# A change to a kernel

A Trainium2 kernel in raw Bass. Each change is traced through the code before it is run; then its result is given, and at the end why.

## The inputs

From the reference program:

~~~python
kernel_name = 'mk_macaron_d1_jaxref_r4_b155b3'
~~~

The reference program's inputs, by name, type and shape:

~~~text
L0_attn_x: float32 [4, 2048, 256]
L0_attn_Wq: float32 [256, 256]
L0_attn_Wk: float32 [256, 256]
L0_attn_Wv: float32 [256, 256]
L0_attn_Wr: float32 [256, 64]
L0_attn_Wo: float32 [256, 256]
L0_ffn_gate_w: float32 [8, 256]
L0_ffn_w1: float32 [8, 256, 256]
L0_ffn_w2: float32 [8, 256, 256]
~~~

## The kernel

This version passes the check below. Parts that the changes do not touch are left out, as marked.

~~~python
import concourse.bass as bass
from concourse import mybir
from contextlib import ExitStack
import numpy as np
F32 = mybir.dt.float32
BF16 = mybir.dt.bfloat16
I32 = mybir.dt.int32
ALU = mybir.AluOpType
ACT = mybir.ActivationFunctionType
AX = mybir.AxisListType
P = 128
D = 256
DK = D // P
LN_EPS = 1e-5
class Chain:
    def __init__(self, eng, sem):
        self.eng, self.sem, self.base, self.n = eng, sem, 0, 0
    def __call__(self, ins):
        self.add(ins)
        self.wait()
    def add(self, ins):
        ins.then_inc(self.sem, 1)
        self.n += 1
    def wait(self):
        self.eng.wait_ge(self.sem, self.base + self.n)
    def at(self, start, i, per):
        self.base, self.n = start + i * per, 0
    def after(self, start, count, per):
        assert self.n == per, (self.n, per)
        self.base, self.n = start + count * per, 0
def identity(pool, chain, tile, n=P):
    chain(pool.memset(tile, 0.0))
    chain(pool.affine_select(out=tile, in_=tile, compare_op=ALU.not_equal, fill=1.0,
                             base=0, pattern=[[-1, n]], channel_multiplier=1))
def build_ffn(nc, name, src, dst, residual, gate_w, w1, w2, table):
    N = src.shape[0]
    T = N // P
    NE, F, _ = w1.shape
    FK = F // P
    CAP = -(-N // NE)
    J = CAP // P
    SLOT_LO = 32
    SLOT_HI = CAP // SLOT_LO
    ROW = table.shape[1]
    GT = 4
    G = T // GT
    XB = 6
    SB = 3
    EARLY = 6
    ZW = P - NE
    LANES = P // NE
    KEYS = N // LANES
# ... lines 53 to 61 stand in the diff
        def sem(n):
            return ctx.enter_context(nc.semaphore(f"{name}_{n}"))
        pair = [ctx.enter_context(nc.psum_tensor(f"{name}_pair{i}", [P, 2, 512], F32)) for i in range(2)]
        bank = [ctx.enter_context(nc.psum_tensor(f"{name}_bank{i}", [P, 512], F32)) for i in range(4)]
        ident = sb("ident", [P, P])
        minus_b = sb("minus_b", [P, P], BF16)
        ones = sb("ones", [P, P], BF16)
        ones_f = sb("ones_f", [P, P])
        before = sb("before", [P, P], BF16)
        lanes = sb("lanes", [P, P], BF16)
        count_i = sb("count_i", [P, T], I32)
        count_b = sb("count_b", [P, T], BF16)
        digits = sb("digits", [P, SLOT_LO, 2], BF16)
        part_i = sb("part_i", [P, 1], I32)
        part = sb("part", [P, 1])
        restart = sb("restart", [P, NE * T], BF16)
# ... lines 78 to 80 left out
        xn = sb("xn", [P, T * D])
# ... lines 82 to 85 left out
        rstd = [sb(f"rstd{q}", [P, GT]) for q in range(SB)]
        shift = [sb(f"shift{q}", [P, GT]) for q in range(SB)]
        logitG = sb("logitG", [P, GT * P])
        prob = sb("prob", [P, NE, T])
        work = sb("work", [P, NE, T])
        ahead = sb("ahead", [P, NE, NE, T], BF16)
        part_sum = [sb(f"part_sum{q}", [P, NE, T]) for q in range(TH)]
        order = sb("order", [P, NE, T])
# ... lines 94 to 103 stand in the diff
        through = sb("through", [P, 2, NE * T])
        total = sb("total", [P, 2, NE], BF16)
        need = sb("need", [P, NE])
        keep = sb("keep", [P, NE, T], BF16)
        place = sb("place", [P, NE, T], mybir.dt.int16)
        hi = sb("hi", [P, NE, T], mybir.dt.int16)
        lo = sb("lo", [P, NE, T], mybir.dt.int16)
        def words(tile, at, n, rows):
            return tile[:, at:at + n].rearrange("p (a b) -> p a b", a=rows)
        def pairs(tile, at, n):
            return tile[:, at:at + n].bitcast(BF16).rearrange("p (t d i) -> p t d i", t=T // 2, i=2)
        PK = SLOT_LO * T // 2
        pick_hi = [pairs(front, 3 * q * PK, PK) for q in range(2)]
        pick_lo = [pairs(front, 3 * q * PK + PK, 2 * PK) for q in range(2)]
        pick_p = [a[:, :, 0:SLOT_LO, :] for a in pick_lo]
        pick_t = [a[:, :, SLOT_LO:, :] for a in pick_lo]
# ... lines 120 to 126 left out
        xeT = words(xn, used, DK * CAP, DK)
        hT = words(xn, used + DK * CAP, FK * CAP, FK)
        tile_of = sb("tile_of", [SLOT_HI, SLOT_LO])
        idx_hi = sb("idx_hi", [SLOT_HI, NE, SLOT_LO], I32)
# ... lines 131 to 134 left out
        w2T = [sb(f"w2T{q}", [P, FK, D]) for q in range(2)]
        slot_score = [sb(f"slot_score{q}", [P, J]) for q in range(2)]
        consts_ready = sem("consts_ready")
        pool_step = sem("pool_step")
        dve_step = sem("dve_step")
        gate_loaded = sem("gate_loaded")
        act_stage = sem("act_stage")
        dve_stage = sem("dve_stage")
# ... lines 143 to 148 stand in the diff
        xn_act = sem("xn_act")
        xn_dve = sem("xn_dve")
        rows_stored = sem("rows_stored")
        turns_ps = sem("turns_ps")
        xnT_ready = sem("xnT_ready")
        logits_ps = sem("logits_ps")
        ahead_ready = sem("ahead_ready")
        part_ready = sem("part_ready")
        weighed_ps = sem("weighed_ps")
        order_moved = sem("order_moved")
        to_sum = sem("to_sum")
        summed_ps = sem("summed_ps")
# ... lines 161 to 172 left out
        slot_score_ready = sem("slot_score_ready")
# ... lines 174 to 178 left out
        idx_ps_bank = bank[0]
        def over_t(a):
            return a.unsqueeze(2).to_broadcast([P, NE, T])
        def over_e(a, n=NE):
            return a.unsqueeze(1).to_broadcast([P, n, T])
        def by_e(a):
            return a.rearrange("p (e t) -> p e t", e=NE)
        def flat(a):
            return a.rearrange("p e t -> p (e t)")
        with nc.Block() as block:
            @block.sync
            def _(sp):
# ... lines 191 to 206 left out
                sp.wait_ge(dve_stage, ORDER_READY)
                for e in range(1, NE, 2):
                    sp.dma_start(key[e * LANES:(e + 1) * LANES, :].rearrange("g (a t) -> g a t", t=T),
                                 order[:, e, :]).then_inc(order_moved, 16)
                sp.wait_ge(dve_stage, SCORE_READY)
# ... lines 212 to 232 left out
            def _(pool):
# ... lines 234 to 236 left out
                ch(pool.iota(count_i[:, :], [[1, T]], base=0, channel_multiplier=0))
                ch(pool.iota(part_i[:, :], [[0, 1]], base=0, channel_multiplier=1))
                pool.tensor_copy(part[:, :], part_i[:, :]).then_inc(consts_ready, 1)
                ch(pool.tensor_copy(count_b[:, :], count_i[:, :]))
                ch(pool.memset(minus_b[:, :], 0.0))
                ch(pool.affine_select(out=minus_b[:, :], in_=minus_b[:, :], compare_op=ALU.not_equal, fill=-1.0,
                                      base=0, pattern=[[-1, P]], channel_multiplier=1))
                ch(pool.memset(before[:, :], 1.0))
                ch(pool.affine_select(out=before[:, :], in_=before[:, :], compare_op=ALU.is_gt, fill=0.0,
                                      base=0, pattern=[[1, P]], channel_multiplier=-1))
                lanes_e = lanes[:, :].rearrange("p (e g) -> p e g", g=LANES)
                ch(pool.memset(lanes[:, :], 1.0))
                ch(pool.affine_select(out=lanes_e, in_=lanes_e, compare_op=ALU.is_ge, fill=0.0,
# ... lines 250 to 255 stand in the diff
                ch(pool.memset(restart[:, :], 1.0))
                ch(pool.memset(by_e(restart[:, :])[:, :, 0:1], 0.0))
                pool.tensor_copy(digits[:, :, :], count_b[:, 0:SLOT_LO].unsqueeze(2).to_broadcast([P, SLOT_LO, 2])
                                 ).then_inc(consts_ready, 1)
                def gather(e):
                    if e >= 2:
                        pool.wait_ge(turned_ps, (e - 1) * 3)
                        pool.wait_ge(slot_score_ready, e * 2 - 2)
# ... lines 264 to 287 left out
            def _(act):
                act.wait_ge(turns_ps, 1)
                act.activation(gateZ[:, :, ZW:ZW + NE], bank[1][:, 0:DK * NE].rearrange("p (k e) -> p k e", k=DK),
                               ACT.Copy).then_inc(act_stage, 1)
# ... lines 292 to 294 left out
                def normalise(g):
                    act.wait_ge(rstd_ready, g + 1)
                    for t in range(1, GT):
                        last = act.activation(xnG[g][:, t, :], xin[g % XB][:, t, :], ACT.Identity,
                                              bias=shift[g % SB][:, t:t + 1], scale=rstd[g % SB][:, t:t + 1])
                    last.then_inc(xn_act, 1)
# ... lines 301 to 312 left out
                turn(G - 1)
                act.wait_ge(logits_ps, G)
                act.activation(logitG[:, :], bank[0][:, :], ACT.Copy).then_inc(act_stage, 1)
                act.activation(std[0][:, :], var[0][:, :], ACT.Exp)
                act.wait_ge(dve_stage, SHIFTED)
                act.activation(prob[:, :, :], work[:, :, :], ACT.Exp).then_inc(act_stage, 1)
                act.activation(std[1][:, :], var[1][:, :], ACT.Gelu)
                act.wait_ge(dve_stage, ORDER_READY)
# ... lines 321 to 326 stand in the diff
                    act.wait_ge(turned_ps, e * 3 + 1)
                    if e >= 2:
                        act.wait_ge(y_ps, e * J - J)
                    act.activation(w1T[q][:, :, :], ring[0][:, 0, :].rearrange("p (k f) -> p k f", k=DK), ACT.Copy)
                    act.activation(w2T[q][:, :, :], ring[0][:, 1, :].rearrange("p (k d) -> p k d", k=FK),
                                   ACT.Copy).then_inc(turned, 1)
                    for s in range(2):
                        act.wait_ge(turned_ps, e * 3 + 2 + s)
# ... lines 335 to 340 left out
                        for f in range(FK):
                            n = 2 * s + f
                            act.wait_ge(h_ps, e * 4 + n + 1)
                            act.activation(hT[:, f, s * 512:(s + 1) * 512], bank[n % 2][:, :],
# ... lines 345 to 348 left out
            def _(dve):
                ch = Chain(dve, dve_step)
                def statistics(g):
# ... lines 352 to 355 left out
                    ch.wait()
# ... lines 357 to 360 left out
                    ch.wait()
                    dve.tensor_scalar(var[q][:, :], mv[q][:, :, 1], LN_EPS, None, ALU.add).then_inc(var_ready, 1)
                def scale(g):
# ... lines 364 to 366 left out
                    dve.scalar_tensor_tensor(out=shift[q][:, :], in0=mv[q][:, :, 0], scalar=-1.0, in1=rstd[q][:, :],
                                             op0=ALU.mult, op1=ALU.mult).then_inc(rstd_ready, 1)
                    dve.tensor_scalar(xnG[g][:, 0, :], xin[g % XB][:, 0, :], mv[q][:, 0, 0:1], rstd[q][:, 0:1],
                                      ALU.subtract, ALU.mult).then_inc(xn_dve, 1)
                for g in range(2):
                    statistics(g)
                for g in range(G):
                    if g + 2 < G:
                        statistics(g + 2)
                    scale(g)
# ... lines 377 to 379 left out
                logit = bank[1][:, :].rearrange("p (t g e) -> p t g e", t=GT, g=G)
                dve.wait_ge(turns_ps, G + 2)
                ch(dve.tensor_reduce(row_g, logit.rearrange("p t g e -> p g t e"), AX.X, ALU.max))
                dve.tensor_tensor(work[:, :, :].rearrange("p e (g t) -> p e g t", t=GT),
                                  logit.rearrange("p t g e -> p e g t"),
                                  row_g.unsqueeze(1).to_broadcast([P, NE, G, GT]), ALU.subtract).then_inc(dve_stage, 1)
                dve.wait_ge(act_stage, EXPED)
                ch(dve.tensor_reduce(row_t[:, :], by_t(prob), AX.X, ALU.add))
                ch(dve.reciprocal(row_t[:, :], row_t[:, :]))
                ch(dve.tensor_tensor(prob[:, :, :], prob[:, :, :], over_e(row_t[:, :]), ALU.mult))
                def compare(o):
                    if o > 0:
                        last = dve.tensor_tensor(ahead[:, o, 0:o, :], over_e(prob[:, o, :], o), prob[:, 0:o, :], ALU.is_gt)
                        if o < NE - 1:
                            ch.add(last)
                    if o < NE - 1:
                        last = dve.tensor_tensor(ahead[:, o, o + 1:, :], over_e(prob[:, o, :], NE - 1 - o),
                                                 prob[:, o + 1:, :], ALU.is_ge)
                    last.then_inc(ahead_ready, 1)
                def weigh(o):
                    ch.wait()
# ... lines 401 to 403 left out
                    dve.tensor_tensor(part_sum[o % TH][:, :, :], ahead[:, o, :, :], over_e(prob[:, o, :]),
                                      ALU.mult).then_inc(part_ready, 1)
                dve.wait_ge(consts_ready, 2)
# ... lines 407 to 409 left out
                        compare(o + 1)
                    weigh(o)
                dve.wait_ge(weighed_ps, NE)
                ch.add(dve.tensor_scalar(flat(work[:, :, :]), bank[3][:, :], THRESHOLD, NOT_CHOSEN, ALU.is_ge, ALU.mult))
                ch(dve.scalar_tensor_tensor(out=flat(order[:, :, :]), in0=bank[2][:, :], scalar=-1.0, in1=flat(prob[:, :, :]),
                                            op0=ALU.add, op1=ALU.add))
                dve.tensor_tensor(order[:, :, :], order[:, :, :], work[:, :, :], ALU.min).then_inc(dve_stage, 1)
# ... lines 417 to 460 stand in the diff
                    ch(dve.tensor_copy(tile_of[:, :], idx_ps_bank[0:SLOT_HI, 0:SLOT_LO]))
                    dve.scalar_tensor_tensor(
                        out=idx_hi[:, e, :], in0=tile_of[:, :], scalar=float(T),
                        in1=idx_ps_bank[0:SLOT_HI, SLOT_LO:2 * SLOT_LO], op0=ALU.mult, op1=ALU.add).then_inc(idx_hi_ready, 1)
                def picks(e):
                    q = e % 2
                    if e >= 2:
                        dve.wait_ge(idx_ps, e - 1)
                    def of(a):
                        return a.rearrange("p (t i) -> p t i", i=2).unsqueeze(2).to_broadcast(shape)
                    digit = digits[:, :, :].unsqueeze(1).to_broadcast(shape)
                    ch.add(dve.tensor_tensor(pick_hi[q], digit, of(hi[:, e, :]), ALU.is_equal))
                    ch(dve.tensor_tensor(pick_p[q], digit, of(lo[:, e, :]), ALU.is_equal))
                    ch(dve.tensor_tensor(pick_t[q], pick_p[q], of(count_b[:, :]), ALU.mult))
                def finish_picks(e):
                    q = e % 2
                    dve.tensor_scalar(pick_p[q], pick_p[q], part[:, 0:1], None, ALU.mult).then_inc(picks_ready, 1)
                def expert(e):
                    q = e % 2
                    halves = [slice(s * J // 2, (s + 1) * J // 2) for s in range(2)]
                    for s in range(2):
                        dve.wait_ge(gathered[q][s], (e // 2 + 1) * 16 * J // 2)
                        dve.tensor_scalar(slot_score[q][:, halves[s]], rows[q][:, halves[s], D + e], 0.5, None, ALU.mult
                                          ).then_inc(slot_score_ready, 1)
# ... lines 485 to 487 left out
                    dve.wait_ge(slot_score_ready, e * 2 + 2)
                    if e >= 2:
                        dve.wait_ge(added, (e - 1) * J * 16)
                    for j in range(J):
                        dve.wait_ge(y_ps, e * J + j + 1)
                        dve.tensor_scalar(y[q][:, j, :], bank[2 + j % 2][:, 0:D],
                                          slot_score[q][:, j:j + 1], None, ALU.mult).then_inc(y_ready, 1)
                picks(0)
                finish_picks(0)
                picks(1)
# ... lines 498 to 503 stand in the diff
                        take_idx(e + 2)
            @block.tensor
            def _(pe):
                pe.wait_ge(consts_ready, 1)
                pe.wait_ge(gate_loaded, 16)
                for k in range(DK):
                    last = pe.transpose(bank[1][:, k * NE:(k + 1) * NE], gate_in[:, k * P:(k + 1) * P], ident[0:NE, 0:NE])
                last.then_inc(turns_ps, 1)
                pe.wait_ge(act_stage, GATE_TURNED)
                def turn(g):
# ... lines 514 to 517 left out
                    for t in range(GT):
                        for k in range(DK):
                            last = pe.transpose(pair[g % 2][:, k, t * P:(t + 1) * P], xnG[g][:, t, k * P:(k + 1) * P],
                                                ident[:, :])
                    last.then_inc(turns_ps, 1)
                def logits(g):
                    pe.wait_ge(xnT_ready, g + 1)
                    at = ZW - g * NE
                    for k in range(DK):
                        last = pe.matmul(bank[0][:, :], gateZ[:, k, at:at + P], xnT[g % 2][:, k, :],
                                         start=(g == 0 and k == 0), stop=(g == G - 1 and k == DK - 1))
                    last.then_inc(logits_ps, 1)
# ... lines 530 to 534 left out
                pe.wait_ge(act_stage, LOGITS_COPIED)
                for t in range(GT):
                    last = pe.transpose(bank[1][:, t * P:(t + 1) * P], logitG[:, t * P:(t + 1) * P], ident[:, :])
                last.then_inc(turns_ps, 1)
                pe.wait_ge(consts_ready, 2)
                for o in range(NE):
                    pe.wait_ge(ahead_ready, o + 1)
                    pe.matmul(bank[2][:, :], minus_b[:, :], flat(ahead[:, o, :, :]), start=(o == 0), stop=(o == NE - 1))
# ... lines 543 to 558 stand in the diff
                    if e >= 1:
                        pe.wait_ge(idx_hi_ready, e)
                    if e >= 2:
                        pe.wait_ge(h_ready, e * 4 - 4)
                    for t in range(T):
                        last = pe.matmul(idx_ps_bank[0:SLOT_HI, 0:2 * SLOT_LO], pick_hi[q][:, t // 2, :, t % 2],
                                         pick_lo[q][:, t // 2, :, t % 2], start=(t == 0), stop=(t == T - 1))
                    last.then_inc(idx_ps, 1)
                def expert(e):
# ... lines 568 to 578 left out
                    for f in range(FK):
                        for k in range(DK):
                            last = pe.transpose(ring[0][:, 1, (f * DK + k) * P:(f * DK + k + 1) * P],
                                                w2_in[q][:, k, f * P:(f + 1) * P], ident[:, :])
                    last.then_inc(turned_ps, 1)
                    def turn_rows(s):
                        pe.wait_ge(gathered[q][s], (e // 2 + 1) * 16 * J // 2)
                        free(1 + s)
                        for t in range(J // 2):
                            for k in range(DK):
                                last = pe.transpose(ring[1 + s][:, k, t * P:(t + 1) * P],
                                                    rows[q][:, s * (J // 2) + t, k * P:(k + 1) * P], ident[:, :])
                        last.then_inc(turned_ps, 1)
                    def hidden(s):
                        pe.wait_ge(turned, e * 3 + 2 + s)
                        for f in range(FK):
                            n = 2 * s + f
                            if e >= 1 or n >= 2:
                                pe.wait_ge(h_ready, e * 4 + n - 1)
                            for k in range(DK):
                                last = pe.matmul(bank[n % 2][:, :], w1T[q][:, k, f * P:(f + 1) * P],
                                                 xeT[:, k, s * 512:(s + 1) * 512], start=(k == 0), stop=(k == DK - 1))
                            last.then_inc(h_ps, 1)
                    def output(s):
                        for j in range(s * J // 2, (s + 1) * J // 2):
                            pe.wait_ge(h_ready, e * 4 + 2 * s + 2)
                            if e >= 1 or j >= 2:
                                pe.wait_ge(y_ready, e * J + j - 1)
                            for f in range(FK):
                                last = pe.matmul(bank[2 + j % 2][:, 0:D], hT[:, f, j * P:(j + 1) * P],
                                                 w2T[q][:, f, :], start=(f == 0), stop=(f == FK - 1))
                            last.then_inc(y_ps, 1)
                    turn_rows(0)
                    pe.wait_ge(idx_hi_ready, min(e + 2, NE))
                    hidden(0)
                    turn_rows(1)
                    output(0)
                    hidden(1)
# ... lines 617 to 622 stand in the diff
                        slots(e + 2)
def build_attention(nc, x, Wq, Wk, Wv, Wr, Wo, q_parts, k_parts, B):
    N = x.shape[0]
    S = N // B
    TB = S // P
    T = N // P
    H, K = 16, Wr.shape[1] // 16
    HD = D // H
    NF = HD // 2
# ... lines 632 to 643 left out
    CH = 4
# ... lines 645 to 650 left out
    TP = T // G
# ... lines 652 to 655 left out
    TAIL = TP - 4
    NK = G * HK
    NH = G * H
    NEG = -1e30
    ROUND = 1.5 * 2.0 ** 23
    PI = float(np.pi)
    TWO_PI_HI = 6.28125
    TWO_PI_LO = 2.0 * PI - TWO_PI_HI
    freq = [float(f) for f in np.float32(1.0) / np.float32(ROPE_BASE) ** (np.arange(0, HD, 2, dtype=np.float32) / HD)]
    NR = sum(1 for f in freq if f * MAX_POS > 3.0)
    assert (TB, H, K, NC, HEADS, NF, NR) == (16, 16, 4, 4, T, 8, 6) and PHASES[-1][-1] == NC - 1
# ... lines 667 to 704 left out
    def columns(u):
        first, last = tile_pair(u)
        return first[2], last[2] + (CH - last[1]) * P
# ... lines 708 to 712 left out
    turns, at = [], 0
# ... lines 714 to 722 left out
    assert len(posts) == TAIL and max(posts) < len(turns)
# ... lines 724 to 729 left out
    assert len(load_at) == V - 2
    def fin_of(m):
        return LEAD + m - 1 if LEAD + m - 1 < TP else None
    with ExitStack() as ctx:
        def sb(n, shape, dt=F32):
            return ctx.enter_context(nc.sbuf_tensor(f"at_{n}", shape, dt))
        def sem(n):
            return ctx.enter_context(nc.semaphore(f"at_{n}"))
        ring = [ctx.enter_context(nc.psum_tensor(f"at_ring{i}", [P, 1024], F32)) for i in range(2)]
# ... lines 739 to 743 left out
        ones = sb("ones", [P, P])
        before = sb("before", [P, P])
# ... lines 746 to 758 left out
        vo = sb("vo", [P, T, D])
        prob = sb("prob", [P, T, HK])
# ... lines 761 to 777 left out
        over_t = sb("over_t", [P, NK])
# ... lines 779 to 783 left out
        sums = sb("sums", [P, 4, NF * NH])
        parts = sb("parts", [P, 4, PARTS, GP], BF16)
        whole = cs[:, 0, 0:NR * NK]
# ... lines 787 to 807 left out
        names = ("consts_ready pool_step dve_step masked w_loaded w_scaled x_loaded var_ready rs_ready xn_ready xnT_ps "
# ... lines 809 to 832 left out
        def bank(n):
            return side[:, n * 512:(n + 1) * 512]
        PRIME_S, PRIME_U, PRIME_M, PRIME_E = 2, 2, 2, NE_BUF
        def schedule(lead, first_visit, unit, last_projections):
# ... lines 837 to 839 left out
            for m, (start, size) in enumerate(turns):
                for at in range(min(size, U - start)):
                    unit(start + at, at, size == SHORT, new_of(m), fin_of(m), posts.get(m))
            last_projections()
        def scores_bounded(eng, v, held):
            if v == 0 or visits[v][1] != visits[v - 1][1]:
                pairs = pairs_for(v)
                eng.wait_ge(s["bounded_ready"], pairs)
                held["flag"] = eng.value_load(bounded[0:1, pairs - 1:pairs], min_val=0, max_val=1)
            return held["flag"]
        with nc.Block() as block:
            @block.sync
            def _(sp):
                sp.dma_start(xin[:, :, :], x_v[0]).then_inc(s["x_loaded"], 16)
                sp.sem_inc(s["shift_loaded"], 32)
                for w, to in ((Wq, w_in[:, :, 0:D]), (Wk, w_in[:, :, D:2 * D]), (Wv, w_all[:, :, 2 * D:3 * D]),
                              (Wr, w_all[:, :, 3 * D:]), (Wo, wo[:, :, :])):
                    sp.dma_start(to, w.rearrange("(k p) n -> p k n", p=P)).then_inc(s["w_loaded"], 16)
                held = {}
                def load_heads(v):
# ... lines 860 to 864 left out
                    for e, i in enumerate(heads):
# ... lines 866 to 869 left out
                        for at, m, first in K_ROWS:
                            sp.dma_start(kT[q][at * HD:(at + m) * HD, e * nk * P:(e + 1) * nk * P],
                                         k_parts[i, :, first, 0:nk * P].unsqueeze(0).to_broadcast([m, HD, nk * P])
                                         ).then_inc(qk_loaded[q], 16)
                def load_shift(v):
                    q = v % 2
                    nt = shape_of(v)[0] * shape_of(v)[2]
                    with sp.If(scores_bounded(sp, v, held) < 1):
# ... lines 878 to 900 left out
                def unit(u, at, short, new, fin, post):
# ... lines 902 to 913 left out
                def load_residual(post, q):
                    if post > TAIL:
                        sp.wait_ge(s["post_summed"], post - 1)
                    elif post > 0:
# ... lines 918 to 929 left out
                schedule(lead, first_visit, unit, last_projections)
# ... lines 931 to 933 left out
            def _(pool):
                ch = Chain(pool, s["pool_step"])
                ch(pool.memset(ident[:, :], 0.0))
                pool.affine_select(out=ident[:, :], in_=ident[:, :], compare_op=ALU.not_equal, fill=1.0,
                                   base=0, pattern=[[-1, P]], channel_multiplier=1).then_inc(s["consts_ready"], 1)
                ch(pool.memset(before[:, :], 1.0))
                ch(pool.affine_select(out=before[:, :], in_=before[:, :], compare_op=ALU.is_gt, fill=0.0,
                                      base=0, pattern=[[1, P]], channel_multiplier=-1))
                ch(pool.memset(ones[:, :], 1.0))
                for f in range(NF):
                    ch.add(pool.memset(freq_t[:, f, :], freq[f]))
                    ch.add(pool.memset(cos1[:, f, :], float(np.cos(freq[f]) - 1.0)))
                    ch.add(pool.memset(sin1[:, f, :], float(np.sin(freq[f]))))
                ch(pool.memset(half_pi[:, :], PI / 2))
                pool.wait_ge(s["consts_ready"], 1)
                ch(pool.tensor_copy(ident_b[:, :], ident[:, :]))
                pool.tensor_scalar(minus_b[:, :], ident[:, :], -1.0, None, ALU.mult).then_inc(s["consts_ready"], 1)
# ... lines 951 to 955 left out
                pool.affine_select(out=late_qk[:, :], in_=late_qk[:, :], compare_op=ALU.is_ge, fill=NEG,
                                   base=0, pattern=[[-1, P]], channel_multiplier=1).then_inc(s["consts_ready"], 1)
                def mask_late(u):
# ... lines 959 to 961 left out
                    pool.affine_select(out=late, in_=late, compare_op=ALU.is_ge, fill=0.0,
                                       base=0, pattern=[[0, 2], [1, P]], channel_multiplier=-1).then_inc(s["masked"], 1)
                def weigh_nodes(v):
# ... lines 965 to 969 left out
                    for e, i in enumerate(visits[v][0]):
                        pp = of_head(prob[:, :, :], i)[:, 0:nk, :]
                        pool.tensor_tensor(val[q][:, e * nk:(e + 1) * nk, :, HD], pp,
                                           eps_t[:, :].unsqueeze(2).to_broadcast([P, nk, K]), ALU.add).then_inc(s["val_ready"], 1)
                def weigh_values(v, part):
                    q, heads, nk = v % 2, len(visits[v][0]), shape_of(v)[3]
                    i, t0 = visits[v][0][part * CH // nk], part * CH % nk
                    tiles = slice(part * CH, part * CH + CH)
                    pool.wait_ge(s["val_ready"], vals_until(visit_stint[v]) + heads)
                    vv = values_of(i)[:, t0:t0 + CH, :]
                    pool.tensor_tensor(val[q][:, tiles, :, 0:HD], vv.unsqueeze(2).to_broadcast([P, CH, K, HD]),
                                       val[q][:, tiles, :, HD].unsqueeze(3).to_broadcast([P, CH, K, HD]),
                                       ALU.mult).then_inc(s["val_ready"], 1)
# ... lines 983 to 999 left out
                def unit(u, at, short, new, fin, post):
# ... lines 1001 to 1004 left out
                    if 1 < v < V and u - first_unit[v - 1] in part_at:
                        part = part_at.index(u - first_unit[v - 1])
# ... lines 1007 to 1013 left out
            def _(act):
                act.sem_inc(s["exp_ready"], PRIME_S)
                act.preload_act_table_set("natural_log_exp_and_others")
                def rsqrt(t):
# ... lines 1018 to 1020 left out
                    act.activation(rs0[:, :], logv[:, :], ACT.Exp, scale=-0.5).then_inc(s["rs_ready"], 1)
# ... lines 1022 to 1028 left out
                for k in range(DK):
                    for n in range(2):
                        last = act.activation(
                            w_all[:, k, 0:2 * D].rearrange("p (e n h f) -> p n e h f", e=2, n=2, f=NF)[:, n],
                            w_in[:, k, n * D:(n + 1) * D].rearrange("p (h e f) -> p e h f", e=2, f=NF), ACT.Copy, scale=HALF_SCALE)
                last.then_inc(s["w_scaled"], 1)
                def steps(new, fin, post=None):
# ... lines 1036 to 1078 left out
                    def trig():
                        if new is not None:
                            act.wait_ge(s["angle_ready"], new + 1)
                            act.wait_ge(s["consts_ready"], 2)
                            act.activation(cs[:, 1, :], angle[:, :], ACT.Sin)
                            act.activation(cs[:, 0, :], angle_abs, ACT.Sin, bias=half_pi[:, 0:1], scale=-1.0).then_inc(s["trig_ready"], 1)
# ... lines 1085 to 1104 left out
                def unit(u, at, short, new, fin, post):
# ... lines 1106 to 1117 left out
            def _(dve):
                ch = Chain(dve, s["dve_step"])
                held = {}
# ... lines 1121 to 1123 left out
                def statistics(t):
# ... lines 1125 to 1127 left out
                    ch.wait()
                    for g in range(G):
                        ch.add(dve.bn_aggr(mv[:, g, :], stats[:, g, :]))
                    ch.wait()
                    dve.tensor_scalar(var[:, :], mv[:, :, 1], LN_EPS, None, ALU.add).then_inc(s["var_ready"], 1)
                def normalise(t):
# ... lines 1134 to 1141 left out
                    for g in range(G):
                        last = dve.tensor_scalar(xn[:, g, :], xin[:, g, :], mv[:, g, 0:1], rs1[:, g:g + 1], ALU.subtract, ALU.mult)
                    last.then_inc(s["xn_ready"], 1)
                def shift_logits(t):
# ... lines 1146 to 1148 left out
                    dve.tensor_tensor(lv, lv, small[:, :].unsqueeze(2).to_broadcast([P, NH, K]), ALU.subtract).then_inc(s["lg_shifted"], 1)
                def node_softmax(t):
# ... lines 1151 to 1154 left out
                    dve.tensor_tensor(of_pair(prob[:, :, :], t).rearrange("p g (h k) -> p (g h) k", k=K), ev,
                                      small[:, :].unsqueeze(2).to_broadcast([P, NH, K]), ALU.mult).then_inc(s["p_ready"], 1)
                def probabilities(t):
                    return of_pair(prob[:, :, :], t).rearrange("p g n -> p (g n)")
                def positions(t):
                    dve.wait_ge(s["consts_ready"], 2)
                    dve.wait_ge(s["pos_ps"], t + 1)
                    dve.tensor_scalar(pos[:, :], side[:, 0:NK], 0.0, float(MAX_POS), ALU.max, ALU.min).then_inc(s["pos_taken"], 1)
# ... lines 1163 to 1175 left out
                def angles(t):
# ... lines 1177 to 1182 left out
                    dve.scalar_tensor_tensor(out=angle_abs, in0=angle[:, :], scalar=-1.0, in1=angle[:, :],
                                             op0=ALU.mult, op1=ALU.max).then_inc(s["angle_ready"], 1)
# ... lines 1185 to 1192 left out
                def node_sums(n):
                    ch.wait()
# ... lines 1195 to 1212 left out
                def rotate(t):
# ... lines 1214 to 1219 left out
                    ch.wait()
# ... lines 1221 to 1229 left out
                def bound(t):
                    dve.wait_ge(s["sq_ps"], t + 1)
                    ch(dve.tensor_reduce(sq_top[:, :], side[0:1, 0:P], AX.X, ALU.max))
                    dve.tensor_scalar(bounded[:, t:t + 1], sq_top[:, :], LIMIT / 2, None, ALU.is_le).then_inc(s["bounded_ready"], 1)
                def mix_nodes(u):
# ... lines 1235 to 1237 left out
                    dve.tensor_tensor(mixed[:, :, :, :], mix[n % 2][:, 0:CH * K * VW].rearrange("p (t k w) -> p t k w", t=CH, k=K),
                                      pp.unsqueeze(3).to_broadcast([P, CH, K, VW]), ALU.mult).then_inc(s["u_taken"], 1)
# ... lines 1240 to 1242 left out
                    dve.tensor_tensor(outputs_of(i)[:, c * CH:(c + 1) * CH, :], summed[:, :, 0:HD],
                                      recip[:, :].unsqueeze(2).to_broadcast([P, CH, HD]), ALU.mult).then_inc(s["o_ready"], 1)
                def maxima(v):
# ... lines 1246 to 1257 left out
                    dve.tensor_scalar(ntop[:, 0:nt], ntop[:, 0:nt], -1.0, None, ALU.mult).then_inc(s["top_ready"], 1)
# ... lines 1259 to 1262 left out
                    dve.tensor_tensor(shift[0:nt, 1, :], ring[0][0:nt, 0:P], shift[0:nt, 0, :], ALU.subtract).then_inc(s["shift_ready"], 1)
                def add_residual(post, q, at):
                    dve.wait_ge(s["post_ps"], post + 1)
                    count = post + 1 if post < TAIL else TAIL + (post - TAIL) // 2 + 1 if q == 0 else (post - TAIL) // 2 + 1
                    dve.wait_ge(res_loaded[q], count * 16)
                    if count > 1:
                        dve.wait_ge(out_stored[q], count * 16 - 16)
                    dve.tensor_tensor(yout[q], bank(at).rearrange("p (g d) -> p g d", g=G), xres[q], ALU.add).then_inc(s["post_summed"], 1)
# ... lines 1271 to 1300 left out
                def unit(u, at, short, new, fin, post):
# ... lines 1302 to 1306 left out
                    step = where.index(at) if at in where else None
# ... lines 1308 to 1346 left out
            def _(pe):
                held = {}
                pe.sem_inc(s["av_done"], PRIME_E)
                pe.wait_ge(s["consts_ready"], 1)
# ... lines 1351 to 1361 left out
                def weighted(u):
# ... lines 1363 to 1371 left out
                    def add(tile, t, col, first, last):
                        for h in range(0, P, HALF):
                            m = pe.matmul(mix[block_of[u] % 2][h:h + HALF, t * K * VW:(t + 1) * K * VW],
                                          ew[u % NE_BUF][:, col + h:col + h + HALF],
                                          val[q][:, tile0 + tile, :, :].rearrange("p k w -> p (k w)"),
                                          start=first, stop=last, skip_group_check=True)
                        return m
                    late = u in late_of
                    whole = [(j, t, at + (t - first) * P) for j, first, at in tile_pair(u) for t in range(first + late, CH)]
# ... lines 1381 to 1413 left out
                def steps(new, fin, post=None, early=False):
# ... lines 1415 to 1458 left out
                    def sums_before():
                        if new is not None:
# ... lines 1461 to 1465 left out
                            pe.wait_ge(s["consts_ready"], 2)
# ... lines 1467 to 1535 left out
                def unit(u, at, short, new, fin, post):
# ... lines 1537 to 1553 left out
                def first_visit():
                    pe.wait_ge(s["consts_ready"], 3)
# ... lines 1556 to 1576 left out
def macaron_block(nc, x, Wq, Wk, Wv, Wr, Wo, gate_w, w1, w2, out):
# ... lines 1578 to 1580 left out
    N = x.shape[0]
# ... lines 1582 to 1589 left out
_OUTS = [((4, 2048, 256), 'float32')]
def kernel(**inputs):
# ... lines 1592 to 1606 left out
    got = tuple(r.results[0][f"out_{i}_dram"] for i in range(len(_OUTS)))
    return got[0]
~~~

## The check

Each version is built for the chip and then run in the instruction-level simulator with its race detector on. The run must end, and the outputs must be finite and agree with the reference within bounds. A version can fail by a data race, a semaphore race, a deadlock, NaN or inf, wrong values, a read of memory that it has not written, or a refusal by the build. The simulator fills memory that was never written with NaN and refuses most reads of bytes that still belong to an earlier tile.

## Change 1, to the kernel above

~~~diff
--- before.py
+++ after.py
@@ -53,9 +53,16 @@
     TH = 4
     THRESHOLD = 0.9
     NOT_CHOSEN = -8.0
-    SEARCH = 27
+    WHOLE = 2.0 ** 11
+    UNIT = 2.0 ** -24
+    ROUND = 1.5 * 2.0 ** 23
+    ROUNDS = 9
+    STEPS = [[3.0 ** (ROUNDS - 1 - n) * unit for n in range(ROUNDS)] for unit in (1.0, UNIT)]
+    LOWEST = [NOT_CHOSEN * WHOLE, -0.5 / WHOLE]
+    FIRST = 2
     MOVES = 16 * NE
     assert (T, NE, DK, FK, SLOT_HI, KEYS) == (64, 8, 2, 2, 32, 512)
+    assert 3 ** ROUNDS > -LOWEST[0] and 3 ** ROUNDS > (1 / WHOLE - LOWEST[1]) / UNIT
     with ExitStack() as ctx:
         def sb(n, shape, dt=F32):
             return ctx.enter_context(nc.sbuf_tensor(f"{name}_{n}", shape, dt))
@@ -94,10 +101,16 @@
         score = sb("score", [P, T, NE])
         row_t = sb("row_t", [P, T])
         key = sb("key", [P, KEYS])
-        hit = sb("hit", [P, KEYS], BF16)
-        count = sb("count", [P, 1], BF16)
-        low = sb("low", [P, 1])
-        cand = sb("cand", [P, 1])
+        key_part = [sb("key_whole", [P, KEYS]), sb("key_rest", [P, KEYS])]
+        hit = [sb(f"hit{c}", [P, KEYS], BF16) for c in range(2)]
+        count = [sb(f"count{c}", [P, 1], BF16) for c in range(2)]
+        lanes_half = sb("lanes_half", [P, P], BF16)
+        steps = sb("steps", [P, 2 * ROUNDS, 2])
+        low = [sb(f"low{h}", [P, 1]) for h in range(2)]
+        threshold = sb("threshold", [P, 1])
+        base = sb("base", [P, 2])
+        cand = sb("cand", [P, 2])
+        held = sb("held", [P, 2])
         got = sb("got", [P, 1])
         low_row = sb("low_row", [P, P])
         mask = sb("mask", [P, 2, NE * T], BF16)
@@ -143,6 +156,7 @@
         x_loaded = [sem(f"x_loaded{b}") for b in range(XB)]
         GATE_TURNED, LOGITS_COPIED, EXPED = 1, 2, 3
         SHIFTED, ORDER_READY, SCORE_READY = 1, 2, 3
+        CANDS_READY, COUNTED = SCORE_READY, EXPED
         var_ready = sem("var_ready")
         std_ready = sem("std_ready")
         rstd_ready = sem("rstd_ready")
@@ -250,6 +264,11 @@
                                       base=0, pattern=[[-LANES, NE], [0, LANES]], channel_multiplier=1))
                 ch(pool.affine_select(out=lanes_e, in_=lanes_e, compare_op=ALU.is_ge, fill=0.0,
                                       base=LANES - 1, pattern=[[LANES, NE], [0, LANES]], channel_multiplier=-1))
+                ch(pool.tensor_scalar(lanes_half[:, :], lanes[:, :], -0.5, None, ALU.mult))
+                for h in range(2):
+                    for n in range(ROUNDS):
+                        ch.add(pool.memset(steps[:, h * ROUNDS + n, 0:1], STEPS[h][n]))
+                        ch.add(pool.memset(steps[:, h * ROUNDS + n, 1:2], 2 * STEPS[h][n] - STEPS[h][-1] / 2))
                 ch(pool.memset(ones[:, :], 1.0))
                 ch(pool.memset(ones_f[:, :], 1.0))
                 ch(pool.memset(ahead[:, :, :, :], 0.0))
@@ -321,6 +340,10 @@
                 for e in range(0, NE, 2):
                     act.dma_start(key[e * LANES:(e + 1) * LANES, :].rearrange("g (a t) -> g a t", t=T),
                                   order[:, e, :]).then_inc(order_moved, 16)
+                for n in range(2 * ROUNDS):
+                    act.wait_ge(dve_stage, CANDS_READY + n + 1)
+                    act.activation(hit[1][:, :], key_part[n // ROUNDS][:, :], ACT.Sign, bias=cand[:, 1:2], scale=-1.0,
+                                   accum_out=count[1][:, :]).then_inc(act_stage, 1)
                 def expert(e):
                     q = e % 2
                     ring = [pair[(3 * e + s) % 2] for s in range(3)]
@@ -417,44 +440,76 @@
                 dve.scalar_tensor_tensor(out=score[:, :, :].rearrange("p t e -> p e t"), in0=by_e(bank[3][:, :]),
                                          scalar=THRESHOLD, in1=prob[:, :, :], op0=ALU.is_lt,
                                          op1=ALU.mult).then_inc(dve_stage, 1)
-                ch(dve.memset(low[:, :], NOT_CHOSEN))
-                ch(dve.memset(cand[:, :], NOT_CHOSEN / 2))
+                for h in range(2):
+                    ch.add(dve.memset(low[h][:, :], LOWEST[h]))
+                dve.wait_ge(consts_ready, 2)
                 dve.wait_ge(order_moved, MOVES)
-                for n in range(SEARCH):
-                    step = -NOT_CHOSEN / 2 / 2 ** n
-                    with nc.allow_low_precision("whole numbers from -256 to 256 are exact"):
-                        dve.tensor_scalar(hit[:, :], key[:, :], cand[:, 0:1], -KEYS / 2.0, ALU.is_ge, ALU.add,
-                                          accum_out=count[:, :]).then_inc(to_sum, 1)
-                    dve.wait_ge(summed_ps, n + 1)
-                    ch(dve.tensor_scalar(got[:, :], bank[0][:, 0:1], float(CAP - N // 2), step, ALU.is_ge, ALU.mult))
-                    ch.add(dve.scalar_tensor_tensor(out=cand[:, :], in0=got[:, :], scalar=step / 2, in1=low[:, :],
-                                                    op0=ALU.add, op1=ALU.add))
-                    ch(dve.tensor_tensor(low[:, :], low[:, :], got[:, :], ALU.add))
-                dve.tensor_scalar(low_row[:, :], ones_f[:, :], low[:, 0:1], None, ALU.mult).then_inc(to_sum, 1)
-                dve.wait_ge(summed_ps, SEARCH + 1)
-                low_e = bank[1][:, 0:P].rearrange("p (e g) -> p e g", g=LANES)[:, :, 0]
-                ch.add(dve.tensor_tensor(by_e(mask[:, 0, :]), order[:, :, :], over_t(low_e), ALU.is_gt))
-                ch(dve.tensor_tensor(by_e(mask[:, 1, :]), order[:, :, :], over_t(low_e), ALU.is_equal))
-                for n in range(2):
-                    ch.add(dve.tensor_tensor_scan(through[:, n, :], restart[:, :], mask[:, n, :], 0.0, ALU.mult, ALU.add))
-                ch.wait()
-                dve.tensor_copy(total[:, :, :], through[:, :, :].rearrange("p n (e t) -> p n e t", t=T)[:, :, :, T - 1]
-                                ).then_inc(to_sum, 1)
-                dve.wait_ge(summed_ps, SEARCH + 2)
-                above, level = by_e(through[:, 0, :]), by_e(through[:, 1, :])
-                ch.add(dve.tensor_tensor(level, level, over_t(bank[2][:, NE:2 * NE]), ALU.add))
-                ch(dve.tensor_scalar(need[:, :], bank[2][:, 2 * NE:3 * NE], -1.0, float(CAP), ALU.mult, ALU.add))
-                ch(dve.scalar_tensor_tensor(out=need[:, :], in0=need[:, :], scalar=0.0, in1=bank[2][:, 0:NE],
-                                            op0=ALU.max, op1=ALU.add))
-                ch.add(dve.tensor_tensor(keep[:, :, :], level, over_t(need[:, :]), ALU.is_le))
-                ch(dve.tensor_tensor(work[:, :, :], level, over_t(need[:, :]), ALU.min))
-                ch.add(dve.tensor_tensor(flat(keep[:, :, :]), flat(keep[:, :, :]), mask[:, 1, :], ALU.mult))
-                ch(dve.tensor_tensor(work[:, :, :], work[:, :, :], above, ALU.add))
-                ch(dve.tensor_tensor(flat(keep[:, :, :]), flat(keep[:, :, :]), mask[:, 0, :], ALU.add))
-                ch(dve.tensor_tensor(work[:, :, :], work[:, :, :], keep[:, :, :], ALU.mult))
-                ch(dve.tensor_scalar(place[:, :, :], work[:, :, :], -1.0, None, ALU.add))
-                ch.add(dve.tensor_scalar(hi[:, :, :], place[:, :, :], SLOT_LO.bit_length() - 1, None, ALU.logical_shift_right))
-                ch(dve.tensor_scalar(lo[:, :, :], place[:, :, :], SLOT_LO - 1, None, ALU.bitwise_and))
+                ch(dve.tensor_scalar(key_part[0][:, :], key[:, :], WHOLE, ROUND, ALU.mult, ALU.add))
+                ch(dve.tensor_scalar(key_part[0][:, :], key_part[0][:, :], -ROUND, -1.0, ALU.add, ALU.min))
+                def search(h):
+                    for n in range(ROUNDS):
+                        at = h * ROUNDS + n
+                        if n == 0:
+                            last = dve.tensor_scalar(cand[:, :], steps[:, at, :], low[h][:, 0:1], None, ALU.add)
+                        else:
+                            last = dve.scalar_tensor_tensor(out=cand[:, :], in0=got[:, :].to_broadcast([P, 2]), scalar=STEPS[h][n - 1],
+                                                            in1=base[:, :], op0=ALU.mult, op1=ALU.add)
+                        last.then_inc(dve_stage, 1)
+                        dve.wait_ge(dve_stage, CANDS_READY + at + 1)
+                        with nc.allow_low_precision("whole numbers from -256 to 256 are exact"):
+                            dve.tensor_scalar(hit[0][:, :], key_part[h][:, :], cand[:, 0:1], -KEYS / 2.0, ALU.is_ge, ALU.add,
+                                              accum_out=count[0][:, :]).then_inc(to_sum, 1)
+                        if n > 0:
+                            ch(dve.scalar_tensor_tensor(out=low[h][:, :], in0=got[:, :], scalar=STEPS[h][n - 1], in1=low[h][:, :],
+                                                        op0=ALU.mult, op1=ALU.add))
+                        elif h == 0:
+                            ch.add(dve.scalar_tensor_tensor(out=key_part[1][:, :], in0=key_part[0][:, :], scalar=-1.0 / WHOLE,
+                                                            in1=key[:, :], op0=ALU.mult, op1=ALU.add))
+                        if n + 1 < ROUNDS:
+                            ch(dve.tensor_scalar(base[:, :], steps[:, at + 1, :], low[h][:, 0:1], None, ALU.add))
+                        dve.wait_ge(summed_ps, at + 1)
+                        ch(dve.tensor_scalar(held[:, :], bank[0][:, 0:2], float(CAP - N // 2), 0.0, ALU.is_ge, ALU.add,
+                                             accum_out=got[:, :]))
+                    ch(dve.scalar_tensor_tensor(out=low[h][:, :], in0=got[:, :], scalar=STEPS[h][-1], in1=low[h][:, :],
+                                                op0=ALU.mult, op1=ALU.add))
+                search(0)
+                ch(dve.scalar_tensor_tensor(out=key_part[1][:, :], in0=key_part[0][:, :], scalar=low[0][:, 0:1], in1=key_part[1][:, :],
+                                            op0=ALU.subtract, op1=ALU.add))
+                search(1)
+                ch(dve.scalar_tensor_tensor(out=threshold[:, :], in0=low[0][:, :], scalar=1.0 / WHOLE, in1=low[1][:, :],
+                                            op0=ALU.mult, op1=ALU.add))
+                dve.tensor_scalar(low_row[:, :], ones_f[:, :], threshold[:, 0:1], None, ALU.mult).then_inc(to_sum, 1)
+                dve.wait_ge(summed_ps, 2 * ROUNDS + 1)
+                def place_slots(part, a, b):
+                    n, es = b - a, slice(a, b)
+                    ts = slice(a * T, b * T)
+                    def wide(w):
+                        return w.unsqueeze(2).to_broadcast([P, n, T])
+                    low_e = bank[1][:, 0:P].rearrange("p (e g) -> p e g", g=LANES)[:, es, 0]
+                    ch.add(dve.tensor_tensor(by_e(mask[:, 0, :])[:, es, :], order[:, es, :], wide(low_e), ALU.is_gt))
+                    ch(dve.tensor_tensor(by_e(mask[:, 1, :])[:, es, :], order[:, es, :], wide(low_e), ALU.is_equal))
+                    for m in range(2):
+                        ch.add(dve.tensor_tensor_scan(through[:, m, ts], restart[:, ts], mask[:, m, ts], 0.0, ALU.mult, ALU.add))
+                    ch.wait()
+                    dve.tensor_copy(total[:, :, es], through[:, :, :].rearrange("p n (e t) -> p n e t", t=T)[:, :, es, T - 1]
+                                    ).then_inc(to_sum, 1)
+                    dve.wait_ge(summed_ps, 2 * ROUNDS + 2 + part)
+                    above, level = by_e(through[:, 0, :])[:, es, :], by_e(through[:, 1, :])[:, es, :]
+                    sums = bank[2 + part]
+                    ch.add(dve.tensor_tensor(level, level, wide(sums[:, NE + a:NE + b]), ALU.add))
+                    ch(dve.tensor_scalar(need[:, es], sums[:, 2 * NE + a:2 * NE + b], -1.0, float(CAP), ALU.mult, ALU.add))
+                    ch(dve.scalar_tensor_tensor(out=need[:, es], in0=need[:, es], scalar=0.0, in1=sums[:, a:b],
+                                                op0=ALU.max, op1=ALU.add))
+                    ch.add(dve.tensor_tensor(keep[:, es, :], level, wide(need[:, es]), ALU.is_le))
+                    ch(dve.tensor_tensor(work[:, es, :], level, wide(need[:, es]), ALU.min))
+                    ch.add(dve.tensor_tensor(keep[:, es, :], keep[:, es, :], by_e(mask[:, 1, :])[:, es, :], ALU.mult))
+                    ch(dve.tensor_tensor(work[:, es, :], work[:, es, :], above, ALU.add))
+                    ch(dve.tensor_tensor(keep[:, es, :], keep[:, es, :], by_e(mask[:, 0, :])[:, es, :], ALU.add))
+                    ch(dve.tensor_tensor(work[:, es, :], work[:, es, :], keep[:, es, :], ALU.mult))
+                    ch(dve.tensor_scalar(place[:, es, :], work[:, es, :], -1.0, None, ALU.add))
+                    ch.add(dve.tensor_scalar(hi[:, es, :], place[:, es, :], SLOT_LO.bit_length() - 1, None, ALU.logical_shift_right))
+                    ch(dve.tensor_scalar(lo[:, es, :], place[:, es, :], SLOT_LO - 1, None, ALU.bitwise_and))
+                place_slots(0, 0, FIRST)
                 shape = [P, T // 2, SLOT_LO, 2]
                 def take_idx(e):
                     dve.wait_ge(idx_ps, e + 1)
@@ -498,6 +553,7 @@
                 take_idx(0)
                 finish_picks(1)
                 take_idx(1)
+                place_slots(1, FIRST, NE)
                 for e in range(NE):
                     expert(e)
                     if e + 2 < NE:
@@ -543,16 +599,22 @@
                     pe.wait_ge(part_ready, o + 1)
                     pe.matmul(bank[3][:, :], ident[:, :], flat(part_sum[o % TH][:, :, :]), start=(o == 0),
                               stop=(o == NE - 1)).then_inc(weighed_ps, 1)
-                for n in range(SEARCH):
+                for n in range(2 * ROUNDS):
                     pe.wait_ge(to_sum, n + 1)
-                    pe.matmul(bank[0][:, 0:1], lanes[:, :], count[:, :], start=True, stop=True).then_inc(summed_ps, 1)
-                pe.wait_ge(to_sum, SEARCH + 1)
+                    pe.matmul(bank[0][:, 0:1], lanes[:, :], count[0][:, :], start=True, stop=True)
+                    pe.wait_ge(act_stage, COUNTED + n + 1)
+                    pe.matmul(bank[0][:, 1:2], lanes_half[:, :], count[1][:, :], start=True, stop=True).then_inc(summed_ps, 1)
+                pe.wait_ge(to_sum, 2 * ROUNDS + 1)
                 pe.transpose(bank[1][:, 0:P], low_row[:, :], ident[:, :]).then_inc(summed_ps, 1)
-                pe.wait_ge(to_sum, SEARCH + 2)
-                pe.matmul(bank[2][:, 0:NE], before[:, :], total[:, 0, :], start=True, stop=True)
-                pe.matmul(bank[2][:, NE:2 * NE], before[:, :], total[:, 0, :], start=True, stop=False)
-                pe.matmul(bank[2][:, NE:2 * NE], before[:, :], total[:, 1, :], start=False, stop=True)
-                pe.matmul(bank[2][:, 2 * NE:3 * NE], ones[:, :], total[:, 0, :], start=True, stop=True).then_inc(summed_ps, 1)
+                def sum_totals(part, a, b):
+                    pe.wait_ge(to_sum, 2 * ROUNDS + 2 + part)
+                    sums = bank[2 + part]
+                    pe.matmul(sums[:, a:b], before[:, :], total[:, 0, a:b], start=True, stop=True)
+                    pe.matmul(sums[:, NE + a:NE + b], before[:, :], total[:, 0, a:b], start=True, stop=False)
+                    pe.matmul(sums[:, NE + a:NE + b], before[:, :], total[:, 1, a:b], start=False, stop=True)
+                    pe.matmul(sums[:, 2 * NE + a:2 * NE + b], ones[:, :], total[:, 0, a:b], start=True, stop=True
+                              ).then_inc(summed_ps, 1)
+                sum_totals(0, 0, FIRST)
                 def slots(e):
                     q = e % 2
                     pe.wait_ge(picks_ready, e + 1)
@@ -617,6 +679,7 @@
                     output(1)
                 for q in range(2):
                     slots(q)
+                sum_totals(1, FIRST, NE)
                 for e in range(NE):
                     expert(e)
                     if e + 2 < NE:
~~~

### Trace

1. The hunks in order.
 - Constants: `SEARCH` goes; `ROUNDS = 9`, `STEPS`, `LOWEST`, `FIRST = 2` come.
 - Buffers: two `key_part` (2048 B each), a second `hit` and `count`, `lanes_half`, `steps`, `low[2]`, `threshold`, `base`, `cand` [P,2], `held`.
 - Semaphore values: `CANDS_READY = 3` on `dve_stage`, `COUNTED = 3` on `act_stage`.
 - Pool: fills `lanes_half` and `steps`.
 - ScalarE: 18 Sign activations into `count[1]`.
 - VectorE: the ternary `search(0)`, `search(1)`, then `place_slots(0, 0, 2)` before the picks.
 - VectorE: `place_slots(1, 2, 8)` after `take_idx(1)`.
 - PE: two matmuls per round into bank[0] columns 0 and 1; `sum_totals(0)` on bank[2] before the slots; `sum_totals(1)` on bank[3] after `slots(1)`.

2. Constants. 3^9 = 19683, above 16384 and above 1.5 * 8192 = 12288, so both assertions hold. SBUF growth is about 5.5 KiB per partition. The total cannot be formed because declarations are left out.

3. Are the new constants written before use? The `steps` memsets are `ch.add`, and the next `ch(pool.memset(ones...` waits for them. `lanes_half` is inside `ch(...)` after `lanes`. The second `consts_ready` increment follows both. VectorE has the added `dve.wait_ge(consts_ready, 2)`, and PE waited for 2 before its loop over `o`. Closed.

4. Stage semaphores, round 0. After `score`, `dve_stage` is 3. `cand` raises it to 4, which ScalarE and VectorE both await. ScalarE had raised `act_stage` to 3 and its Sign makes 4; PE awaits `COUNTED + 1` = 4. A middle round, at = 9: `dve_stage` 13, `act_stage` 13, `to_sum` 10, `summed_ps` 10. The last, at = 17: 21, 21, 18, 18. The transpose awaits `to_sum` 19 and VectorE `summed_ps` 19. Part 0 uses 20 and 20, part 1 uses 21 and 21. The counts agree.

5. Can `cand` or `count` be overwritten under a reader? VectorE writes the next `cand` after `dve.wait_ge(summed_ps, at + 1)`. The signalling matmul follows PE's waits on `to_sum` and `act_stage`, so both users of `cand` are finished. The next `count[0]` and `count[1]` writes lie behind the same wait. `base` is rewritten only after the `dve_stage` wait shows that `cand` has read it. `got` is rewritten after its `low` reader was waited for. Closed by those waits.

6. `key_part`. Both writes of part 0 are chained before the first `cand`. Part 1 is written in round 0 by `ch.add` while ScalarE reads part 0; the `ch(...)` on `base` waits for it. The correction after `search(0)` is chained, and ScalarE reads part 1 only from at = 9. Closed.

7. Does the second `start=True` in bank[0] damage column 0? The Trainium skill's PSUM page says `first_mm` clears bits, not data. Column 0 is a finished sum, so it stays. VectorE's previous read of bank[0] was chained before the next `to_sum`.

8. Values. With half-step offsets no key equals `cand[1]`, so the Sign sum is 512 - 2c. This is an even integer within ±512, exact in bf16, and times -0.5 gives c - 256. Sixteen lanes give C - 4096, and the bound is 1024 - 4096. `got` is 0, 1 or 2. Recurrence: at round 1 `cand` = got*6561 + steps[1] + low, then `low` takes the same product. The last digit is added after the loop. Low 0 starts at -16384, which is -8*2048.

9. The fine search. Keys are multiples of 2^-24, the sum of an integer and `prob` below zero. The remainder lies in [-2^-12, 2^-11], covered by 19683 units from `LOWEST[1]`. Keys of another whole part lie about one away. `threshold` reproduces a key exactly, so the equality mask works.

10. Operands. `held` and `got` are fp32. The ScalarE `accum_out` is bf16 and stands outside `allow_low_precision`, unlike the VectorE one. Whether the builder tests that form is not printed, and the Trainium skill does not say. It stays an open risk.

11. `place_slots(0)`: `sum_totals(0)` writes bank[2] columns 0:2, 8:10 and 16:18. The VectorE reads are chained before `picks(0)`. `slots(0)` awaits `picks_ready`, so all later PE work, expert 0 included, is ordered after these reads.

12. `place_slots(1)`, SBUF and bank[1]. It handles experts 2 to 7; `hi[:, e]` and `lo[:, e]` for e = 0, 1 came from part 0. It reads `bank[1][:, 0:P]` for `low_e`, and `hidden(0)` with n = 1 writes bank[1]. The masks are waited for before `total` raises `to_sum` to 21, and PE awaits 21 before expert 0. Closed.

13. `place_slots(1)`, bank[3]. After `summed_ps` 21 VectorE reads `sums[:, 10:16]`, `sums[:, 18:24]` and `sums[:, 2:8]` of bank[3]. Who next writes bank[3]? In `output(0)` of expert 0, j = 1 gives `bank[2 + j % 2][:, 0:D]`, bank[3] columns 0 to 255, covering those columns. Does anything hold PE until VectorE has read?
 - `if e >= 1 or j >= 2: pe.wait_ge(y_ready, ...)` is false for e = 0, j = 1. The first `y_ready` wait is at j = 2, after the write.
 - `pe.wait_ge(h_ready, 2)` is met by ScalarE's hT activations, which await `h_ps`.
 - `pe.wait_ge(turned, 2)` has its weight increment on ScalarE. ScalarE awaits `turned_ps` 2 for the rows; the row copy itself is left out.
 - `pe.wait_ge(gathered[0][0], ...)` comes from gathers that need indices from `take_idx(0)`, issued before `place_slots(1)`.
 - `pe.wait_ge(idx_hi_ready, 2)` is met by `take_idx(1)`, also before `place_slots(1)`.
 No printed wait between PE's `summed_ps` 21 increment and the j = 1 matmul depends on VectorE progress past `take_idx(1)`.

14. Could the old code have had the same gap? There, all bank[2] sums were read before `picks(0)`, so `picks_ready` ordered them. The VectorE `score` read of bank[3] also precedes the picks. The gap comes from moving part 1 behind the picks and onto bank[3]. In real time the gather and transposes probably leave room, but that is timing, not an order. The PSUM page asks for a semaphore guard by bank.

15. The left-out PE lines of `expert` and VectorE lines 485 to 487 might hold a wait, but nothing printed points to one. Deadlock: `sum_totals(1)` needs `to_sum` 21, which needs `take_idx(1)`, which needs `slots(1)`, issued earlier on PE. No cycle.

16. Weighing: the search arithmetic and its handshakes hold. The fault met on printed lines is the unordered pair on bank[3]: VectorE's reads of the part 1 sums and expert 0's j = 1 matmul. A builder refusal of the bf16 accumulator or lack of space is possible but unsupported. The forecast is a data race.

Verdict before the run: it fails with a data race (chance of passing: 30 in 100).

### Result

The version was refused by the build.

~~~text
ValueError: Not accumulating in float32! This might be a precision bug. Fix or silence `with nc.allow_low_precision(reason=...):`
  line 1668, in kernel: macaron_block(nc, *args)
  line 1649, in macaron_block: build_ffn(nc, "ffn1", x, out, True, gate_w, w1, w2, table)
  line 306, in build_ffn: @block.scalar
  line 345, in _: act.activation(hit[1][:, :], key_part[n // ROUNDS][:, :], ACT.Sign, bias=cand[:, 1:2], scale=-1.0,
~~~

## Trying a fix

Step 10 named this open risk: the refused `act.activation` writes its `accum_out` to `count[1]`, declared BF16, outside any `allow_low_precision`. The accumulator has to be fp32, and `lanes_half`, the matmul operand paired with it, fp32 as well.

~~~diff
--- before.py
+++ after.py
@@ -104,6 +104,6 @@
         key_part = [sb("key_whole", [P, KEYS]), sb("key_rest", [P, KEYS])]
         hit = [sb(f"hit{c}", [P, KEYS], BF16) for c in range(2)]
-        count = [sb(f"count{c}", [P, 1], BF16) for c in range(2)]
-        lanes_half = sb("lanes_half", [P, P], BF16)
+        count = [sb("count0", [P, 1], BF16), sb("count1", [P, 1])]
+        lanes_half = sb("lanes_half", [P, P])
         steps = sb("steps", [P, 2 * ROUNDS, 2])
         low = [sb(f"low{h}", [P, 1]) for h in range(2)]
~~~

The Sign sum now lands in fp32, and both operands of its matmul are fp32, as in the `ident` by `part_sum` matmul. The values -0.5 and even counts up to 512 stay exact. SBUF grows by 258 bytes of data per partition. The refusal came before any run, so the unordered bank[3] pair of step 13 may now show; only a left-out wait would hold it. Failure there is likelier than a pass. Chance of passing: 34 in 100.

The patched version failed with a data race.

~~~text
PsumBankConflict: PSUM bank conflict (core 0): PE WRITE(ffn1_bank3) and the earlier DVE READ(ffn1_bank3) both use PSUM bank 7, partitions 0-31, and nothing orders them: the earlier instruction is DVE instruction #356 and engine PE is only synchronized with DVE instructions through #353. Two engines may not access one 2048-byte PSUM bank within the same 32-partition quadrant at the same time, reads included and whether or not their bytes overlap (here partitions 0-127 on DVE and 0-127 on PE): the bank is one single-ported RAM per partition and the hardware does not arbitrate. On trn2 the NEFF runs to completion and NRT reports TRAINIUM_NC_ERROR_TYPE_PSUM_COLLISION (NRT_EXEC_COMPLETED_WITH_ERR, code 1004), a colliding read can return corrupted data and a colliding Activation or DVE write is mostly dropped; measured for every pairing of a PE write, an Activation read or write and a DVE read or write in one block, clean across quadrants and across banks. Order the two with a semaphore wait, or put them on different banks. (neuron-cc's scheduler fences such pairs, in a pass concourse does
~~~

### A second try, on top of the first

The first fault is gone: the build is past and the race it hid, found in step 13, shows. The DVE read, #356, is likely `place_slots(1)`'s second write of `need`, its third and last read of `sums`, if #353 is the `total` copy that raises `to_sum` to 21. PE knows DVE only through #353. The PE write is likely expert 0's j = 1 matmul into bank[3], for which `y_ready` is not awaited. A wait by PE on an increment made by that last read would order the two. `dve_stage` stands at 21 after 18 rounds; giving it that increment makes 22 for part 0 and 23 for part 1. Awaiting 23 directly after `sum_totals(1, FIRST, NE)` guards every later bank[3] write. Part 0 is already ordered through `picks_ready`. The message is cut at its end.

~~~diff
--- before.py
+++ after.py
@@ -499,6 +499,7 @@
                     ch.add(dve.tensor_tensor(level, level, wide(sums[:, NE + a:NE + b]), ALU.add))
                     ch(dve.tensor_scalar(need[:, es], sums[:, 2 * NE + a:2 * NE + b], -1.0, float(CAP), ALU.mult, ALU.add))
-                    ch(dve.scalar_tensor_tensor(out=need[:, es], in0=need[:, es], scalar=0.0, in1=sums[:, a:b],
-                                                op0=ALU.max, op1=ALU.add))
+                    dve.scalar_tensor_tensor(out=need[:, es], in0=need[:, es], scalar=0.0, in1=sums[:, a:b],
+                                             op0=ALU.max, op1=ALU.add).then_inc(dve_stage, 1)
+                    dve.wait_ge(dve_stage, CANDS_READY + 2 * ROUNDS + 1 + part)
                     ch.add(dve.tensor_tensor(keep[:, es, :], level, wide(need[:, es]), ALU.is_le))
                     ch(dve.tensor_tensor(work[:, es, :], level, wide(need[:, es]), ALU.min))
@@ -681,4 +682,5 @@
                     slots(q)
                 sum_totals(1, FIRST, NE)
+                pe.wait_ge(dve_stage, CANDS_READY + 2 * ROUNDS + 2)
                 for e in range(NE):
                     expert(e)
~~~

PE issues no expert matmul until the last bank[3] read has finished, and the two earlier reads were awaited before it. DVE still waits for `need` before using it, now on `dve_stage`. No deadlock arises: the reads need only `summed_ps` 21, raised before the new PE wait. Earlier `dve_stage` waits stop at 21 and their increments come first. A left-out use of `dve_stage`, or wrong values not yet compared, remains the risk. A pass is likely. Chance of passing: 85 in 100.

The patched version passed the check.

The pass confirms that the fp32 sum clears the refusal and that the wait for 23 orders the bank[3] reads; the patched version was not run on a chip. It cures both faults with more order than needed: expert 0's transposes, `hidden(0)` and the j = 0 matmul now also wait. A wait before its j = 1 matmul would be narrower. Matching the instruction numbers to printed lines stays an inference. The first try's sentence that the accumulator "has to be fp32" is too strict, since the builder's message also accepts the call under `nc.allow_low_precision`.

## Why change 1 failed

The builder's own message gives the first rule: the accumulator output of an `act.activation` is float32, or its call stands under `nc.allow_low_precision`. The removed search loop had that guard around its bf16 `count`.

The second rule comes from the race message: two engines' accesses to one PSUM bank and quadrant need an order, whichever bytes they touch. Before the change, VectorE's reads of the totals stood ahead of `picks(0)`.

On a chip. The build refuses this version, so no program exists and nothing reaches a chip.

The trace in hindsight. Step 10 reached the right call and then left it as "an open risk"; step 16 called a refusal of the bf16 accumulator "unsupported". The printed code pointed the other way: the same diff guards `count[0]` and leaves its bf16 twin `count[1]` bare, and the removed loop had the guard too. Step 8's exactness argument is right, but exact values do not satisfy a check on the dtype.

Step 13's missing order was real: the first try's run reported it once the refusal was gone. Step 15's doubt about left-out lines is settled too, since none of them ordered the pair. Step 16 forecast the race as the result, but a build refusal comes before any race in the simulator.

To carry over. When a change adds an instruction with `accum_out`, look at that tile's dtype and at whether this very call stands under `nc.allow_low_precision`. A guard on a twin call on another engine does not cover it, and exact values do not excuse it from the builder. When PSUM reads move behind a signal that used to follow them, look for what now orders them before another engine's next access to the same bank and quadrant.
